# A change to a kernel

A Trainium2 kernel in raw Bass. Each change is traced through the code before it is run; then its result is given, and at the end why.

## The inputs

From the reference program:

~~~python
kernel_name = 'mk_rec_standalone_d1_rec_r8_06926e'
_drawn_inputs = setup_inputs
def setup_inputs(seed: int=0):
    np.random.seed(seed)
    _w = jnp.asarray
    def _rec_inputs():
        import jax
        import jax.numpy as jnp
        _rk = jax.random.key(seed)
        r_inputs = -0.000292821 + 1.00034 * jax.random.normal(jax.random.fold_in(_rk, 1), (1024, 32, 64), jnp.float32)
        return r_inputs
    r_inputs = _rec_inputs()
    def _L0_rec_setup():
        import jax, jax.numpy as jnp
        import numpy as np
        B, F_SIZE, DIM = (256, 32, 64)
        LAYER_SIZES = (128, 128)
        def _cin_forward(inputs, Ws, bs):
            batch, _, dim = inputs.shape
            x0 = inputs
            h = inputs
            finals = []
            n_layers = len(Ws)
            for i in range(n_layers):
                H = h.shape[1]
                M = x0.shape[1]
                z = jnp.einsum('bhd,bmd->bhmd', h, x0).reshape(batch, H * M, dim)
                out = jnp.einsum('bcd,oc->bod', z, Ws[i]) + bs[i][None, :, None]
                out = jax.nn.relu(out)
                size = Ws[i].shape[0]
                if i != n_layers - 1:
                    h = out[:, :size // 2, :]
                    finals.append(out[:, size // 2:, :])
                else:
                    finals.append(out)
            result = jnp.concatenate(finals, axis=1)
            return jnp.sum(result, axis=-1)
        key = jax.random.key(seed)
        k1, k2, k3 = jax.random.split(key, 3)
        inputs = jax.random.normal(k1, (B, F_SIZE, DIM), dtype=jnp.float32)
        W0 = jax.random.normal(k2, (128, F_SIZE * F_SIZE), dtype=jnp.float32) * 0.03
        b0 = jnp.zeros((128,), dtype=jnp.float32)
        W1 = jax.random.normal(k3, (128, 64 * F_SIZE), dtype=jnp.float32) * 0.03
        b1 = jnp.zeros((128,), dtype=jnp.float32)
        return {'inputs': inputs, 'W0': W0, 'b0': b0, 'W1': W1, 'b1': b1}
    _L0_rec_all = _L0_rec_setup()
    _L0_rec_in = {k: v for k, v in _L0_rec_all.items() if k in ('W0', 'b0', 'W1', 'b1')}
    del _L0_rec_all
    return {'r_inputs': r_inputs, 'L0_rec_W0': _L0_rec_in['W0'], 'L0_rec_b0': _L0_rec_in['b0'], 'L0_rec_W1': _L0_rec_in['W1'], 'L0_rec_b1': _L0_rec_in['b1']}
def setup_inputs(seed=0):
    import zlib
    import numpy as np
    out = dict(_drawn_inputs(seed))
    spreads = {'L0_rec_b0': (0.0, 0.1), 'L0_rec_b1': (0.0, 0.1)}
    factors = {}
    for name, (base, spread) in spreads.items():
        noise = np.random.default_rng([zlib.crc32(name.encode()), seed]).standard_normal(out[name].shape)
        drawn = base * np.exp(spread * noise) if base else spread * noise
        out[name] = jnp.asarray(drawn.astype(out[name].dtype))
    for name, factor in factors.items():
        out[name] = (out[name] * factor).astype(out[name].dtype)
    return out
~~~

## The kernel

This version passes the check below.

~~~python
from contextlib import ExitStack
import concourse.bass as bass
from concourse import mybir
F32 = mybir.dt.float32
F32R = mybir.dt.float32r
ALU = mybir.AluOpType
ACT = mybir.ActivationFunctionType
AX_X = mybir.AxisListType.X
P = 128
N = 512
DIM = 64
BPC = N // DIM
BODY = 4
RING = 4
GPC = 5
LOADS = 5
def past(count, n):
    return not isinstance(count, int) or count >= n
def build(nc, xT, w0, w0swap, w1, wuv, sel, b0, b1, outT):
    S = xT.shape[1]
    CHUNKS = S // N
    BATCH = S // DIM
    assert CHUNKS % BODY == 0 and (BODY * GPC) % RING == 0
    with ExitStack() as ctx:
        def sb(name, shape, dt=F32):
            return ctx.enter_context(nc.sbuf_tensor(name, shape, dt))
        def sem(name):
            return ctx.enter_context(nc.semaphore(name))
        q = sb("q", [P, BODY, 4, N])
        a = sb("a", [P, BODY, N])
        uv = sb("uv", [P, BODY, 2, N])
        z = sb("z", [P, RING, 4, N])
        zuv = sb("zuv", [P, 2, N])
        w0_sb = sb("w0_sb", [P, 4, P])
        w0s_sb = sb("w0s_sb", [P, 4, P])
        w1_sb = sb("w1_sb", [P, 16, P])
        wuv_sb = sb("wuv_sb", [P, P])
        sel_sb = sb("sel_sb", [P, 4, P])
        selr = sb("selr", [P, 4, P], F32R)
        b0_sb = sb("b0_sb", [P, 1])
        b1_sb = sb("b1_sb", [P, 1])
        r0 = sb("r0", [P, 2, N])
        hs = sb("hs", [P, 2, N], F32R)
        r1 = sb("r1", [P, 2, N])
        sum0 = sb("sum0", [P, BATCH])
        sum1 = sb("sum1", [P, BATCH])
        p_ps = ctx.enter_context(nc.psum_tensor("p_ps", [P, 4, N], F32))
        out0 = ctx.enter_context(nc.psum_tensor("out0", [P, 2, N], F32))
        out1 = ctx.enter_context(nc.psum_tensor("out1", [P, 2, N], F32))
        weights_loaded = sem("weights_loaded")
        x_loaded = [sem(f"x_loaded{s}") for s in range(BODY)]
        w_ready = sem("w_ready")
        sel_ready = sem("sel_ready")
        z_ready = sem("z_ready")
        zuv_ready = sem("zuv_ready")
        group_done = sem("group_done")
        layer0_done = sem("layer0_done")
        r0_ready = sem("r0_ready")
        hh_ready = sem("hh_ready")
        hl_ready = sem("hl_ready")
        p_ready = sem("p_ready")
        r1_ready = sem("r1_ready")
        sum0_ready = sem("sum0_ready")
        sum1_ready = sem("sum1_ready")
        stored = sem("stored")
        block = ctx.enter_context(nc.Block())
        def x_rows(pattern, row, c):
            return bass.AP(xT.tensor, row * S + c * N, [[st * S, n] for st, n in pattern] + [[1, N]])
        def run(eng, chunk):
            for c in range(BODY):
                chunk(c, c)
            with eng.Fori(BODY, CHUNKS - BODY, BODY) as base:
                for k in range(BODY):
                    chunk(base + k, k)
            for k in range(BODY):
                chunk(CHUNKS - BODY + k, k)
        def group1(c, j):
            return c * GPC + 2 + j - (isinstance(c, int) and c == CHUNKS - 1)
        def slot1(c, k, j):
            return (k * GPC + 2 + j - (isinstance(c, int) and c == CHUNKS - 1)) % RING
        def visit(c):
            return c // BODY + 1
        @block.sync
        def _(sp):
            def load(c, k):
                if past(c, BODY):
                    sp.wait_ge(z_ready, (c - BODY) * GPC + 6)
                sp.dma_start(q[:, k], x_rows([(0, 16), (4, 8), (1, 4)], 0, c)).then_inc(x_loaded[k], 16)
                sp.dma_start(a[0:96, k], x_rows([(4, 3), (1, 4), (4, 8)], 4, c)).then_inc(x_loaded[k], 16)
                sp.dma_start(a[96:128, k], x_rows([(1, 4), (4, 8)], 44, c)).then_inc(x_loaded[k], 16)
                sp.dma_start(uv[:, k, 0], x_rows([(0, 8), (1, 16)], 0, c)).then_inc(x_loaded[k], 16)
                sp.dma_start(uv[:, k, 1], x_rows([(0, 2), (1, 64)], 76, c)).then_inc(x_loaded[k], 16)
            run(sp, load)
            sp.wait_ge(sum0_ready, CHUNKS)
            sp.wait_ge(sum1_ready, CHUNKS)
            sp.dma_start(outT[0:64, :], sum0[64:128, :]).then_inc(stored, 16)
            sp.dma_start(outT[64:192, :], sum1[:, :]).then_inc(stored, 16)
            sp.wait_ge(stored, 32)
        @block.scalar
        def _(act):
            for dst, src in ((w0_sb, w0), (w0s_sb, w0swap), (w1_sb, w1), (wuv_sb, wuv), (sel_sb, sel), (b0_sb, b0), (b1_sb, b1)):
                act.dma_start(dst[:], src).then_inc(weights_loaded, 16)
            act.wait_ge(weights_loaded, 7 * 16)
            nc.scalar.activation(selr[:], sel_sb[:], ACT.Copy).then_inc(sel_ready, 1)
            def relu0(c, k):
                act.wait_ge(layer0_done, c + 1)
                if past(c, 2):
                    act.wait_ge(sum0_ready, c - 1)
                    act.wait_ge(hl_ready, c - 1)
                    act.wait_ge(p_ready, c - 1)
                nc.scalar.activation(r0[:, k % 2], out0[:, k % 2], ACT.Relu, bias=b0_sb[:]).then_inc(r0_ready, 1)
                nc.scalar.activation(hs[0:64, k % 2], out0[0:64, k % 2], ACT.Relu, bias=b0_sb[0:64]).then_inc(hh_ready, 1)
            def relu1(c, k):
                act.wait_ge(group_done, group1(c, 3) + 1)
                if past(c, 2):
                    act.wait_ge(sum1_ready, c - 1)
                nc.scalar.activation(r1[:, k % 2], out1[:, k % 2], ACT.Relu, bias=b1_sb[:]).then_inc(r1_ready, 1)
            relu0(0, 0)
            def chunk(c, k):
                if past(c, 1):
                    relu1(c - 1, (k - 1) % BODY)
                if not (isinstance(c, int) and c + 1 >= CHUNKS):
                    relu0(c + 1, (k + 1) % BODY)
            run(act, chunk)
            relu1(CHUNKS - 1, BODY - 1)
        @block.vector
        def _(dve):
            dve.wait_ge(weights_loaded, 7 * 16)
            nc.vector.tensor_tensor(w0_sb[:], w0_sb[:], w0s_sb[:], ALU.add).then_inc(w_ready, 1)
            def products0(c, k, g, slot):
                dve.wait_ge(x_loaded[k], 16 * LOADS * visit(c))
                if past(g, RING):
                    dve.wait_ge(group_done, g - RING + 1)
                nc.vector.tensor_tensor(z[:, slot], a[:, k].unsqueeze(1).to_broadcast([P, 4, N]), q[:, k], ALU.mult).then_inc(z_ready, 1)
                if past(c, 2):
                    dve.wait_ge(layer0_done, c - 1)
                nc.vector.tensor_tensor(zuv[:, k % 2], uv[:, k, 0], uv[:, k, 1], ALU.mult).then_inc(zuv_ready, 1)
            def products1(c, k, j, g, slot):
                if j == 0:
                    dve.wait_ge(p_ready, c + 1)
                if past(g, RING):
                    dve.wait_ge(group_done, g - RING + 1)
                nc.vector.tensor_tensor(z[:, slot], p_ps[:], q[:, k, j].unsqueeze(1).to_broadcast([P, 4, N]), ALU.mult).then_inc(z_ready, 1)
            def low_h(c, k):
                dve.wait_ge(r0_ready, c + 1)
                dve.wait_ge(hh_ready, c + 1)
                nc.vector.tensor_tensor(hs[64:128, k % 2], r0[0:64, k % 2], hs[0:64, k % 2].bitcast(F32), ALU.subtract).then_inc(hl_ready, 1)
            def sums0(c, k):
                nc.vector.tensor_reduce(sum0[64:128, bass.ds(c * BPC, BPC)], r0[64:128, k % 2].rearrange("p (b d) -> p b d", d=DIM), AX_X, ALU.add).then_inc(sum0_ready, 1)
            def sums1(c, k):
                dve.wait_ge(r1_ready, c + 1)
                nc.vector.tensor_reduce(sum1[:, bass.ds(c * BPC, BPC)], r1[:, k % 2].rearrange("p (b d) -> p b d", d=DIM), AX_X, ALU.add).then_inc(sum1_ready, 1)
            products0(0, 0, 0, 0)
            products0(1, 1, 1, 1)
            low_h(0, 0)
            sums0(0, 0)
            def chunk(c, k):
                for j in range(4):
                    products1(c, k, j, group1(c, j), slot1(c, k, j))
                    if j == 2 and not (isinstance(c, int) and c + 1 >= CHUNKS):
                        low_h(c + 1, (k + 1) % BODY)
                if not (isinstance(c, int) and c + 1 >= CHUNKS):
                    sums0(c + 1, (k + 1) % BODY)
                if past(c, 1):
                    sums1(c - 1, (k - 1) % BODY)
                if not (isinstance(c, int) and c + 2 >= CHUNKS):
                    products0(c + 2, (k + 2) % BODY, c * GPC + 6, (k * GPC + 6) % RING)
            run(dve, chunk)
            sums1(CHUNKS - 1, BODY - 1)
        @block.tensor
        def _(pe):
            pe.wait_ge(w_ready, 1)
            pe.wait_ge(sel_ready, 1)
            def contract0(c, k, g, slot):
                if past(c, 2):
                    pe.wait_ge(r0_ready, c - 1)
                    pe.wait_ge(hh_ready, c - 1)
                pe.wait_ge(z_ready, g + 1)
                for j in range(4):
                    last = nc.tensor.matmul(out0[:, k % 2], w0_sb[:, j], z[:, slot, j], start=j == 0, stop=False)
                last.then_inc(group_done, 1)
                pe.wait_ge(zuv_ready, c + 1)
                nc.tensor.matmul(out0[:, k % 2], wuv_sb[0:64], zuv[0:64, k % 2], start=False, stop=True).then_inc(layer0_done, 1)
            def contract1(c, k, j, g, slot):
                if j == 0 and past(c, 2):
                    pe.wait_ge(r1_ready, c - 1)
                pe.wait_ge(z_ready, g + 1)
                for i in range(4):
                    last = nc.tensor.matmul(out1[:, k % 2], w1_sb[:, 4 * j + i], z[:, slot, i], start=j + i == 0, stop=j + i == 6)
                last.then_inc(group_done, 1)
            def select(c, k):
                pe.wait_ge(hl_ready, c + 1)
                pe.wait_ge(hh_ready, c + 1)
                if past(c, 1):
                    pe.wait_ge(z_ready, c * GPC + 1)
                for i in range(4):
                    last = nc.tensor.matmul(p_ps[:, i], selr[:, i], hs[:, k % 2], start=True, stop=True)
                last.then_inc(p_ready, 1)
            contract0(0, 0, 0, 0)
            contract0(1, 1, 1, 1)
            select(0, 0)
            def chunk(c, k):
                for j in range(4):
                    contract1(c, k, j, group1(c, j), slot1(c, k, j))
                    if j == 1 and not (isinstance(c, int) and c + 1 >= CHUNKS):
                        select(c + 1, (k + 1) % BODY)
                if not (isinstance(c, int) and c + 2 >= CHUNKS):
                    contract0(c + 2, (k + 2) % BODY, c * GPC + 6, (k * GPC + 6) % RING)
            run(pe, chunk)
def kernel(r_inputs, L0_rec_W0, L0_rec_b0, L0_rec_W1, L0_rec_b1):
    import numpy as np
    import concourse.bacc as bacc
    from concourse.bass_utils import run_bass_kernel_spmd
    x = np.asarray(r_inputs)
    B, M, D = x.shape
    xT = np.ascontiguousarray(np.transpose(x, (1, 0, 2))).reshape(M, B * D)
    f = np.arange(16)
    xT = np.concatenate([xT, xT[0:12], xT[16:32], xT[16:32]] + [xT[4 * (f // 4) + e] for e in range(4)], axis=0)
    s, i, mb = (t.reshape(-1) for t in np.meshgrid(np.arange(4), np.arange(4), np.arange(8), indexing="ij"))
    block = np.where(s < 3, (mb + s + 1) % 8, 4 + mb % 4)
    fa = 4 * block + i
    w0t = np.ascontiguousarray(np.asarray(L0_rec_W0).T)
    w0t = np.concatenate([w0t, np.zeros((1, 128), w0t.dtype)], axis=0)
    fq = 4 * mb[:, None] + np.arange(4)[None, :]
    w0 = w0t[fa[:, None] * 32 + fq]
    w0swap = w0t[np.where((block != mb)[:, None], fq * 32 + fa[:, None], 1024)]
    wuv = np.concatenate([w0t[f * 32 + 4 * (f // 4) + e] for e in range(4)], axis=0)
    wuv = np.concatenate([wuv, wuv], axis=0)
    w1 = np.asarray(L0_rec_W1).reshape(128, 16, 4, 8, 4).transpose(1, 3, 4, 2, 0).reshape(128, 16, 128)
    sel = np.zeros((128, 4, 128), np.float32)
    r = np.arange(128)
    for ii in range(4):
        sel[4 * (r // 8) + ii, ii, r] = 1
        sel[64 + 4 * (r // 8) + ii, ii, r] = 1
    arrays = {"xT": xT, "w0": w0, "w0swap": w0swap, "w1": w1, "wuv": wuv, "sel": sel,
              "b0": np.asarray(L0_rec_b0).reshape(128, 1), "b1": np.asarray(L0_rec_b1).reshape(128, 1)}
    arrays = {n: np.ascontiguousarray(v) for n, v in arrays.items()}
    nc = bacc.Bacc("TRN2", target_bir_lowering=False, num_devices=1)
    args = [nc.dram_tensor(n, v.shape, mybir.dt.from_np(v.dtype), kind="ExternalInput").ap() for n, v in arrays.items()]
    outT = nc.dram_tensor("outT", (192, B), F32, kind="ExternalOutput").ap()
    build(nc, *args, outT)
    res = run_bass_kernel_spmd(nc, [arrays], core_ids=[0])
    return np.ascontiguousarray(res.results[0]["outT"].T)
~~~

## The check

Each version is built for the chip and then run in the instruction-level simulator with its race detector on. The run must end, and the outputs must be finite and agree with the reference within bounds. A version can fail by a data race, a semaphore race, a deadlock, NaN or inf, wrong values, a read of memory that it has not written, or a refusal by the build. The simulator fills memory that was never written with NaN and refuses most reads of bytes that still belong to an earlier tile.

## Change 1, to the kernel above

~~~diff
--- before.py
+++ after.py
@@ -13,10 +13,18 @@
 BODY = 4
 RING = 4
 GPC = 5
-LOADS = 5
+LOADS = 7
+BY_POOL = (3, 3, 2, 3, 2)
+BY_DVE = (0, 0, 0, 0, 2)
+SPLIT = tuple(p + d for p, d in zip(BY_POOL, BY_DVE))
+NATIVE1 = [4 * j + n for j in range(4) for n in range(SPLIT[j], 4)]
+PAIRS = 40
+COPY1, COPY2, COPY3 = [(0, 0, 40)], [(40, 0, 24), (104, 24, 16)], [(64, 0, 40)]
+UVP = 3 * PAIRS
+ROW_BLOCKS, ROW_OPPOSITE, ROW_PAIRS = 4, 44, 76
 def past(count, n):
     return not isinstance(count, int) or count >= n
-def build(nc, xT, w0, w0swap, w1, wuv, sel, b0, b1, outT):
+def build(nc, xT, w0, w0swap, w1, sel, takes, b0, b1, outT):
     S = xT.shape[1]
     CHUNKS = S // N
     BATCH = S // DIM
@@ -24,35 +32,56 @@
     with ExitStack() as ctx:
         def sb(name, shape, dt=F32):
             return ctx.enter_context(nc.sbuf_tensor(name, shape, dt))
+        def ps(name, shape):
+            return ctx.enter_context(nc.psum_tensor(name, shape, F32))
         def sem(name):
             return ctx.enter_context(nc.semaphore(name))
         q = sb("q", [P, BODY, 4, N])
-        a = sb("a", [P, BODY, N])
-        uv = sb("uv", [P, BODY, 2, N])
+        auv = sb("auv", [P, 2, 3, N])
         z = sb("z", [P, RING, 4, N])
-        zuv = sb("zuv", [P, 2, N])
-        w0_sb = sb("w0_sb", [P, 4, P])
-        w0s_sb = sb("w0s_sb", [P, 4, P])
-        w1_sb = sb("w1_sb", [P, 16, P])
-        wuv_sb = sb("wuv_sb", [P, P])
-        sel_sb = sb("sel_sb", [P, 4, P])
+        zh = sb("zh", [P, RING, 4, N], F32R)
+        zl = sb("zl", [P, RING, 4, N], F32R)
+        zuv = sb("zuv", [P, N], F32R)
+        staged_w1 = z[:, RING - 2].rearrange("p s n -> p (s n)").rearrange("p (s o) -> p s o", o=P)
+        staged = z[:, RING - 1].rearrange("p s n -> p (s n)").rearrange("p (s o) -> p s o", o=P)
+        staged_w0, staged_w0swap, staged_sel = staged[:, 0:5], staged[:, 5:10], staged[:, 10:14]
+        w0f = sb("w0f", [P, 5, P])
+        w0h = sb("w0h", [P, 5, P], F32R)
+        w0l = sb("w0l", [P, 5, P], F32R)
+        wuv_low = sb("wuv_low", [P, P])
+        wuv = sb("wuv", [P, P], F32R)
+        w1f = sb("w1f", [P, max(1, len(NATIVE1)), P])
+        w1h = sb("w1h", [P, 16, P], F32R)
+        w1l = sb("w1l", [P, 16, P], F32R)
         selr = sb("selr", [P, 4, P], F32R)
+        takes_sb = sb("takes_sb", [P, 2])
         b0_sb = sb("b0_sb", [P, 1])
         b1_sb = sb("b1_sb", [P, 1])
-        r0 = sb("r0", [P, 2, N])
         hs = sb("hs", [P, 2, N], F32R)
-        r1 = sb("r1", [P, 2, N])
+        r1 = sb("r1", [P, N])
         sum0 = sb("sum0", [P, BATCH])
         sum1 = sb("sum1", [P, BATCH])
-        p_ps = ctx.enter_context(nc.psum_tensor("p_ps", [P, 4, N], F32))
-        out0 = ctx.enter_context(nc.psum_tensor("out0", [P, 2, N], F32))
-        out1 = ctx.enter_context(nc.psum_tensor("out1", [P, 2, N], F32))
-        weights_loaded = sem("weights_loaded")
+        p_ps = ps("p_ps", [P, 4, N])
+        au_ps = ps("au_ps", [P, 2, N])
+        out0 = ps("out0", [P, N])
+        out1 = ps("out1", [P, N])
+        w0_loaded = sem("w0_loaded")
+        w1_loaded = sem("w1_loaded")
         x_loaded = [sem(f"x_loaded{s}") for s in range(BODY)]
-        w_ready = sem("w_ready")
-        sel_ready = sem("sel_ready")
+        w0f_ready = sem("w0f_ready")
+        w0h_ready = sem("w0h_ready")
+        w0l_ready = sem("w0l_ready")
+        selr_ready = sem("selr_ready")
+        w1h_ready = sem("w1h_ready")
+        w1l_ready = sem("w1l_ready")
+        au_ready = sem("au_ready")
         z_ready = sem("z_ready")
-        zuv_ready = sem("zuv_ready")
+        zh_ready = sem("zh_ready")
+        zl_pool_ready = sem("zl_pool_ready")
+        zl_dve_ready = sem("zl_dve_ready")
+        uv_ready = sem("uv_ready")
+        uvh_ready = sem("uvh_ready")
+        uvl_ready = sem("uvl_ready")
         group_done = sem("group_done")
         layer0_done = sem("layer0_done")
         r0_ready = sem("r0_ready")
@@ -64,32 +93,48 @@
         sum1_ready = sem("sum1_ready")
         stored = sem("stored")
         block = ctx.enter_context(nc.Block())
-        def x_rows(pattern, row, c):
-            return bass.AP(xT.tensor, row * S + c * N, [[st * S, n] for st, n in pattern] + [[1, N]])
+        def is_last(c, n=1):
+            return isinstance(c, int) and c >= CHUNKS - n
+        def group1(c, j):
+            return c * GPC + 2 + j - is_last(c)
+        def slot1(c, k, j):
+            return (k * GPC + 2 + j - is_last(c)) % RING
+        def group0(c):
+            return c if isinstance(c, int) and c < 2 else (c - 2) * GPC + 6
+        def slot0(c, k):
+            return c % RING if isinstance(c, int) and c < 2 else ((k - 2) % BODY * GPC + 6) % RING
+        def among1(c, j, slabs):
+            has = [n > 0 for n in slabs]
+            return 2 * has[4] + c * sum(has) + sum(has[:j + 1]) - (has[4] and is_last(c))
+        def among0(c, slabs):
+            has = [n > 0 for n in slabs]
+            return (c + 1) * has[4] if isinstance(c, int) and c < 2 else 2 * has[4] + (c - 1) * sum(has)
         def run(eng, chunk):
-            for c in range(BODY):
-                chunk(c, c)
+            for k in range(BODY):
+                chunk(k, k)
             with eng.Fori(BODY, CHUNKS - BODY, BODY) as base:
                 for k in range(BODY):
                     chunk(base + k, k)
             for k in range(BODY):
                 chunk(CHUNKS - BODY + k, k)
-        def group1(c, j):
-            return c * GPC + 2 + j - (isinstance(c, int) and c == CHUNKS - 1)
-        def slot1(c, k, j):
-            return (k * GPC + 2 + j - (isinstance(c, int) and c == CHUNKS - 1)) % RING
-        def visit(c):
-            return c // BODY + 1
+        def next_(k, n=1):
+            return (k + n) % BODY
+        def x_rows(pattern, row, c):
+            return bass.AP(xT.tensor, row * S + c * N, [[step * S, n] for step, n in pattern] + [[1, N]])
         @block.sync
         def _(sp):
             def load(c, k):
                 if past(c, BODY):
                     sp.wait_ge(z_ready, (c - BODY) * GPC + 6)
+                if past(c, 2):
+                    sp.wait_ge(au_ready, c - 1)
+                    sp.wait_ge(uv_ready, c - 1)
+                sp.dma_start(auv[0:96, k % 2, 0], x_rows([(4, 3), (1, 4), (4, 8)], ROW_BLOCKS, c)).then_inc(x_loaded[k], 16)
+                sp.dma_start(auv[96:128, k % 2, 0], x_rows([(1, 4), (4, 8)], ROW_OPPOSITE, c)).then_inc(x_loaded[k], 16)
+                for first, pair, n in COPY1 + COPY2 + COPY3:
+                    sp.dma_start(auv[first:first + n, k % 2, 1:3],
+                                 x_rows([(1, n), (PAIRS, 2)], ROW_PAIRS + pair, c)).then_inc(x_loaded[k], 16)
                 sp.dma_start(q[:, k], x_rows([(0, 16), (4, 8), (1, 4)], 0, c)).then_inc(x_loaded[k], 16)
-                sp.dma_start(a[0:96, k], x_rows([(4, 3), (1, 4), (4, 8)], 4, c)).then_inc(x_loaded[k], 16)
-                sp.dma_start(a[96:128, k], x_rows([(1, 4), (4, 8)], 44, c)).then_inc(x_loaded[k], 16)
-                sp.dma_start(uv[:, k, 0], x_rows([(0, 8), (1, 16)], 0, c)).then_inc(x_loaded[k], 16)
-                sp.dma_start(uv[:, k, 1], x_rows([(0, 2), (1, 64)], 76, c)).then_inc(x_loaded[k], 16)
             run(sp, load)
             sp.wait_ge(sum0_ready, CHUNKS)
             sp.wait_ge(sum1_ready, CHUNKS)
@@ -98,114 +143,219 @@
             sp.wait_ge(stored, 32)
         @block.scalar
         def _(act):
-            for dst, src in ((w0_sb, w0), (w0s_sb, w0swap), (w1_sb, w1), (wuv_sb, wuv), (sel_sb, sel), (b0_sb, b0), (b1_sb, b1)):
-                act.dma_start(dst[:], src).then_inc(weights_loaded, 16)
-            act.wait_ge(weights_loaded, 7 * 16)
-            nc.scalar.activation(selr[:], sel_sb[:], ACT.Copy).then_inc(sel_ready, 1)
-            def relu0(c, k):
+            for dst, src in ((staged_w0, w0), (staged_w0swap, w0swap), (takes_sb[:], takes), (b0_sb[:], b0)):
+                act.dma_start(dst, src).then_inc(w0_loaded, 16)
+            for dst, src in [(staged_sel, sel), (staged_w1, w1), (b1_sb[:], b1)] + [(w1f[:, n], w1[:, slab]) for n, slab in enumerate(NATIVE1)]:
+                act.dma_start(dst, src).then_inc(w1_loaded, 16)
+            def fetch(c, k):
+                act.wait_ge(x_loaded[k], 16 * LOADS * (c // BODY + 1))
+                if past(c, 1):
+                    act.wait_ge(z_ready, group0(c - 1) + 1)
+                    act.wait_ge(uvl_ready, c)
+                nc.scalar.activation(au_ps[:], auv[:, k % 2, 0:2], ACT.Copy).then_inc(au_ready, 1)
+            def high(j, group, slot):
+                if SPLIT[j]:
+                    act.wait_ge(z_ready, group + 1)
+                    nc.scalar.activation(zh[:, slot, 0:SPLIT[j]], z[:, slot, 0:SPLIT[j]], ACT.Copy).then_inc(zh_ready, 1)
+            def high_uv(c):
+                act.wait_ge(uv_ready, c + 1)
+                if past(c, 1):
+                    act.wait_ge(layer0_done, c)
+                nc.scalar.activation(zuv[0:UVP], au_ps[0:UVP, 1], ACT.Copy).then_inc(uvh_ready, 1)
+            def relu_h(c, k):
                 act.wait_ge(layer0_done, c + 1)
+                nc.scalar.activation(out0[0:64], out0[0:64], ACT.Relu, bias=b0_sb[0:64]).then_inc(r0_ready, 1)
                 if past(c, 2):
-                    act.wait_ge(sum0_ready, c - 1)
-                    act.wait_ge(hl_ready, c - 1)
                     act.wait_ge(p_ready, c - 1)
-                nc.scalar.activation(r0[:, k % 2], out0[:, k % 2], ACT.Relu, bias=b0_sb[:]).then_inc(r0_ready, 1)
-                nc.scalar.activation(hs[0:64, k % 2], out0[0:64, k % 2], ACT.Relu, bias=b0_sb[0:64]).then_inc(hh_ready, 1)
-            def relu1(c, k):
+                act.wait_ge(r0_ready, c + 1)
+                nc.scalar.activation(hs[0:64, k % 2], out0[0:64], ACT.Copy).then_inc(hh_ready, 1)
+            def sums0(c):
+                for b in range(BPC):
+                    row = out0[64:128, b * DIM:(b + 1) * DIM]
+                    last = nc.scalar.activation(row, row, ACT.Relu, bias=b0_sb[64:128],
+                                                accum_out=sum0[64:128, bass.ds(c * BPC + b, 1)])
+                last.then_inc(sum0_ready, 1)
+            def relu1(c):
                 act.wait_ge(group_done, group1(c, 3) + 1)
-                if past(c, 2):
-                    act.wait_ge(sum1_ready, c - 1)
-                nc.scalar.activation(r1[:, k % 2], out1[:, k % 2], ACT.Relu, bias=b1_sb[:]).then_inc(r1_ready, 1)
-            relu0(0, 0)
+                if past(c, 1):
+                    act.wait_ge(sum1_ready, c)
+                nc.scalar.activation(r1[:], out1[:], ACT.Relu, bias=b1_sb[:]).then_inc(r1_ready, 1)
+            fetch(0, 0)
+            act.wait_ge(w0f_ready, 1)
+            nc.scalar.activation(w0h[:], w0f[:], ACT.Copy).then_inc(w0h_ready, 1)
+            high(4, group0(0), slot0(0, 0))
+            high_uv(0)
+            act.wait_ge(w1_loaded, (3 + len(NATIVE1)) * 16)
+            nc.scalar.activation(selr[:], staged_sel, ACT.Copy).then_inc(selr_ready, 1)
+            nc.scalar.activation(w1h[:], staged_w1, ACT.Copy).then_inc(w1h_ready, 1)
+            fetch(1, 1)
+            high(4, group0(1), slot0(1, 1))
+            relu_h(0, 0)
+            sums0(0)
+            high_uv(1)
             def chunk(c, k):
-                if past(c, 1):
-                    relu1(c - 1, (k - 1) % BODY)
-                if not (isinstance(c, int) and c + 1 >= CHUNKS):
-                    relu0(c + 1, (k + 1) % BODY)
+                high(0, group1(c, 0), slot1(c, k, 0))
+                if past(c, 1):
+                    relu1(c - 1)
+                high(1, group1(c, 1), slot1(c, k, 1))
+                if not is_last(c):
+                    relu_h(c + 1, next_(k))
+                high(2, group1(c, 2), slot1(c, k, 2))
+                if not is_last(c, 2):
+                    fetch(c + 2, next_(k, 2))
+                if not is_last(c):
+                    sums0(c + 1)
+                high(3, group1(c, 3), slot1(c, k, 3))
+                if not is_last(c, 2):
+                    high(4, group0(c + 2), slot0(c + 2, next_(k, 2)))
+                    high_uv(c + 2)
             run(act, chunk)
-            relu1(CHUNKS - 1, BODY - 1)
+            relu1(CHUNKS - 1)
+        @block.gpsimd
+        def _(pool):
+            def low(j, highs, slot):
+                if BY_POOL[j]:
+                    pool.wait_ge(zh_ready, highs)
+                    nc.gpsimd.tensor_tensor(zl[:, slot, 0:BY_POOL[j]], z[:, slot, 0:BY_POOL[j]],
+                                            zh[:, slot, 0:BY_POOL[j]].bitcast(F32), ALU.subtract).then_inc(zl_pool_ready, 1)
+            low(4, among0(0, SPLIT), slot0(0, 0))
+            low(4, among0(1, SPLIT), slot0(1, 1))
+            def chunk(c, k):
+                for j in range(4):
+                    low(j, among1(c, j, SPLIT), slot1(c, k, j))
+                if not is_last(c, 2):
+                    low(4, among0(c + 2, SPLIT), slot0(c + 2, next_(k, 2)))
+            run(pool, chunk)
         @block.vector
         def _(dve):
-            dve.wait_ge(weights_loaded, 7 * 16)
-            nc.vector.tensor_tensor(w0_sb[:], w0_sb[:], w0s_sb[:], ALU.add).then_inc(w_ready, 1)
-            def products0(c, k, g, slot):
-                dve.wait_ge(x_loaded[k], 16 * LOADS * visit(c))
-                if past(g, RING):
-                    dve.wait_ge(group_done, g - RING + 1)
-                nc.vector.tensor_tensor(z[:, slot], a[:, k].unsqueeze(1).to_broadcast([P, 4, N]), q[:, k], ALU.mult).then_inc(z_ready, 1)
+            def products0(c, k):
+                slot = slot0(c, k)
+                dve.wait_ge(x_loaded[k], 16 * LOADS * (c // BODY + 1))
+                dve.wait_ge(au_ready, c + 1)
                 if past(c, 2):
-                    dve.wait_ge(layer0_done, c - 1)
-                nc.vector.tensor_tensor(zuv[:, k % 2], uv[:, k, 0], uv[:, k, 1], ALU.mult).then_inc(zuv_ready, 1)
-            def products1(c, k, j, g, slot):
+                    dve.wait_ge(group_done, group0(c) - RING + 1)
+                nc.vector.tensor_tensor(z[:, slot], au_ps[:, 0].unsqueeze(1).to_broadcast([P, 4, N]), q[:, k], ALU.mult).then_inc(z_ready, 1)
+            def products_uv(k):
+                nc.vector.tensor_tensor(au_ps[0:UVP, 1], au_ps[0:UVP, 1], auv[0:UVP, k % 2, 2], ALU.mult).then_inc(uv_ready, 1)
+            def products1(c, k, j):
+                slot = slot1(c, k, j)
                 if j == 0:
                     dve.wait_ge(p_ready, c + 1)
-                if past(g, RING):
-                    dve.wait_ge(group_done, g - RING + 1)
+                if past(group1(c, j), RING):
+                    dve.wait_ge(group_done, group1(c, j) - RING + 1)
                 nc.vector.tensor_tensor(z[:, slot], p_ps[:], q[:, k, j].unsqueeze(1).to_broadcast([P, 4, N]), ALU.mult).then_inc(z_ready, 1)
+            def low(j, highs, slot):
+                if BY_DVE[j]:
+                    dve.wait_ge(zh_ready, highs)
+                    some = slice(BY_POOL[j], SPLIT[j])
+                    nc.vector.tensor_tensor(zl[:, slot, some], z[:, slot, some], zh[:, slot, some].bitcast(F32), ALU.subtract).then_inc(zl_dve_ready, 1)
+            def low_uv(c):
+                dve.wait_ge(uvh_ready, c + 1)
+                nc.vector.tensor_tensor(zuv[64:64 + PAIRS], au_ps[64:64 + PAIRS, 1], zuv[64:64 + PAIRS].bitcast(F32), ALU.subtract).then_inc(uvl_ready, 1)
             def low_h(c, k):
-                dve.wait_ge(r0_ready, c + 1)
                 dve.wait_ge(hh_ready, c + 1)
-                nc.vector.tensor_tensor(hs[64:128, k % 2], r0[0:64, k % 2], hs[0:64, k % 2].bitcast(F32), ALU.subtract).then_inc(hl_ready, 1)
-            def sums0(c, k):
-                nc.vector.tensor_reduce(sum0[64:128, bass.ds(c * BPC, BPC)], r0[64:128, k % 2].rearrange("p (b d) -> p b d", d=DIM), AX_X, ALU.add).then_inc(sum0_ready, 1)
-            def sums1(c, k):
+                nc.vector.tensor_tensor(hs[64:128, k % 2], out0[0:64], hs[0:64, k % 2].bitcast(F32), ALU.subtract).then_inc(hl_ready, 1)
+            def sums1(c):
                 dve.wait_ge(r1_ready, c + 1)
-                nc.vector.tensor_reduce(sum1[:, bass.ds(c * BPC, BPC)], r1[:, k % 2].rearrange("p (b d) -> p b d", d=DIM), AX_X, ALU.add).then_inc(sum1_ready, 1)
-            products0(0, 0, 0, 0)
-            products0(1, 1, 1, 1)
+                nc.vector.tensor_reduce(sum1[:, bass.ds(c * BPC, BPC)], r1[:].rearrange("p (b d) -> p b d", d=DIM), AX_X, ALU.add).then_inc(sum1_ready, 1)
+            dve.wait_ge(w0_loaded, 4 * 16)
+            nc.vector.tensor_tensor(w0f[:], staged_w0, staged_w0swap, ALU.add).then_inc(w0f_ready, 1)
+            products0(0, 0)
+            products_uv(0)
+            dve.wait_ge(w0h_ready, 1)
+            nc.vector.tensor_tensor(w0l[:], w0f[:], w0h[:].bitcast(F32), ALU.subtract).then_inc(w0l_ready, 1)
+            dve.wait_ge(w0l_ready, 1)
+            nc.vector.tensor_scalar(wuv_low[:], w0l[:, 4].bitcast(F32), takes_sb[:, 1:2], None, ALU.mult).then_inc(w0l_ready, 1)
+            dve.wait_ge(w0l_ready, 2)
+            nc.vector.scalar_tensor_tensor(wuv[:], w0h[:, 4].bitcast(F32), takes_sb[:, 0:1], wuv_low[:], ALU.mult, ALU.add).then_inc(w0l_ready, 1)
+            low(4, among0(0, SPLIT), slot0(0, 0))
+            low_uv(0)
+            products0(1, 1)
+            products_uv(1)
+            dve.wait_ge(w1h_ready, 1)
+            nc.vector.tensor_tensor(w1l[:], staged_w1, w1h[:].bitcast(F32), ALU.subtract).then_inc(w1l_ready, 1)
             low_h(0, 0)
-            sums0(0, 0)
+            dve.wait_ge(w1l_ready, 1)
+            dve.wait_ge(selr_ready, 1)
             def chunk(c, k):
-                for j in range(4):
-                    products1(c, k, j, group1(c, j), slot1(c, k, j))
-                    if j == 2 and not (isinstance(c, int) and c + 1 >= CHUNKS):
-                        low_h(c + 1, (k + 1) % BODY)
-                if not (isinstance(c, int) and c + 1 >= CHUNKS):
-                    sums0(c + 1, (k + 1) % BODY)
-                if past(c, 1):
-                    sums1(c - 1, (k - 1) % BODY)
-                if not (isinstance(c, int) and c + 2 >= CHUNKS):
-                    products0(c + 2, (k + 2) % BODY, c * GPC + 6, (k * GPC + 6) % RING)
+                products1(c, k, 0)
+                if not is_last(c):
+                    low(4, among0(c + 1, SPLIT), slot0(c + 1, next_(k)))
+                    low_uv(c + 1)
+                products1(c, k, 1)
+                low(0, among1(c, 0, SPLIT), slot1(c, k, 0))
+                products1(c, k, 2)
+                low(1, among1(c, 1, SPLIT), slot1(c, k, 1))
+                products1(c, k, 3)
+                low(2, among1(c, 2, SPLIT), slot1(c, k, 2))
+                if not is_last(c):
+                    low_h(c + 1, next_(k))
+                if past(c, 1):
+                    sums1(c - 1)
+                if not is_last(c, 2):
+                    products0(c + 2, next_(k, 2))
+                    products_uv(k)
+                low(3, among1(c, 3, SPLIT), slot1(c, k, 3))
             run(dve, chunk)
-            sums1(CHUNKS - 1, BODY - 1)
+            sums1(CHUNKS - 1)
         @block.tensor
         def _(pe):
-            pe.wait_ge(w_ready, 1)
-            pe.wait_ge(sel_ready, 1)
-            def contract0(c, k, g, slot):
-                if past(c, 2):
-                    pe.wait_ge(r0_ready, c - 1)
-                    pe.wait_ge(hh_ready, c - 1)
-                pe.wait_ge(z_ready, g + 1)
-                for j in range(4):
-                    last = nc.tensor.matmul(out0[:, k % 2], w0_sb[:, j], z[:, slot, j], start=j == 0, stop=False)
+            def contract(out, slot, j, among, opens, closes, wf, wh, wl):
+                if SPLIT[j]:
+                    pe.wait_ge(zh_ready, among(SPLIT))
+                for n in range(SPLIT[j]):
+                    nc.tensor.matmul(out, wh(n), zh[:, slot, n], start=opens and n == 0, stop=False)
+                    last = nc.tensor.matmul(out, wl(n), zh[:, slot, n], start=False, stop=False)
+                for n in range(SPLIT[j], 4):
+                    last = nc.tensor.matmul(out, wf(n), z[:, slot, n], start=opens and n == 0, stop=closes and n == 3 and not SPLIT[j])
+                if BY_DVE[j]:
+                    pe.wait_ge(zl_dve_ready, among(BY_DVE))
+                if BY_POOL[j]:
+                    pe.wait_ge(zl_pool_ready, among(BY_POOL))
+                for n in range(SPLIT[j]):
+                    last = nc.tensor.matmul(out, wh(n), zl[:, slot, n], start=False, stop=closes and n == SPLIT[j] - 1)
                 last.then_inc(group_done, 1)
-                pe.wait_ge(zuv_ready, c + 1)
-                nc.tensor.matmul(out0[:, k % 2], wuv_sb[0:64], zuv[0:64, k % 2], start=False, stop=True).then_inc(layer0_done, 1)
-            def contract1(c, k, j, g, slot):
-                if j == 0 and past(c, 2):
-                    pe.wait_ge(r1_ready, c - 1)
-                pe.wait_ge(z_ready, g + 1)
-                for i in range(4):
-                    last = nc.tensor.matmul(out1[:, k % 2], w1_sb[:, 4 * j + i], z[:, slot, i], start=j + i == 0, stop=j + i == 6)
-                last.then_inc(group_done, 1)
+            def contract0(c, k):
+                if past(c, 1):
+                    pe.wait_ge(hl_ready, c)
+                    pe.wait_ge(sum0_ready, c)
+                pe.wait_ge(z_ready, group0(c) + 1)
+                contract(out0[:], slot0(c, k), 4, lambda slabs: among0(c, slabs), True, False,
+                         lambda n: w0f[:, n], lambda n: w0h[:, n], lambda n: w0l[:, n])
+                pe.wait_ge(uvh_ready, c + 1)
+                pe.wait_ge(uvl_ready, c + 1)
+                nc.tensor.matmul(out0[:], wuv[0:UVP], zuv[0:UVP], start=False, stop=True).then_inc(layer0_done, 1)
+            def contract1(c, k, j):
+                if j == 0 and past(c, 1):
+                    pe.wait_ge(r1_ready, c)
+                pe.wait_ge(z_ready, group1(c, j) + 1)
+                contract(out1[:], slot1(c, k, j), j, lambda slabs: among1(c, j, slabs), j == 0, j == 3,
+                         lambda n: w1f[:, NATIVE1.index(4 * j + n)], lambda n: w1h[:, 4 * j + n], lambda n: w1l[:, 4 * j + n])
             def select(c, k):
                 pe.wait_ge(hl_ready, c + 1)
-                pe.wait_ge(hh_ready, c + 1)
-                if past(c, 1):
-                    pe.wait_ge(z_ready, c * GPC + 1)
+                if past(c, 1):
+                    pe.wait_ge(z_ready, group1(c - 1, 3) + 1)
                 for i in range(4):
                     last = nc.tensor.matmul(p_ps[:, i], selr[:, i], hs[:, k % 2], start=True, stop=True)
                 last.then_inc(p_ready, 1)
-            contract0(0, 0, 0, 0)
-            contract0(1, 1, 1, 1)
+            pe.wait_ge(w0h_ready, 1)
+            pe.wait_ge(w0l_ready, 3)
+            contract0(0, 0)
+            pe.wait_ge(selr_ready, 1)
             select(0, 0)
+            contract0(1, 1)
+            pe.wait_ge(w1_loaded, (3 + len(NATIVE1)) * 16)
+            pe.wait_ge(w1h_ready, 1)
+            pe.wait_ge(w1l_ready, 1)
             def chunk(c, k):
-                for j in range(4):
-                    contract1(c, k, j, group1(c, j), slot1(c, k, j))
-                    if j == 1 and not (isinstance(c, int) and c + 1 >= CHUNKS):
-                        select(c + 1, (k + 1) % BODY)
-                if not (isinstance(c, int) and c + 2 >= CHUNKS):
-                    contract0(c + 2, (k + 2) % BODY, c * GPC + 6, (k * GPC + 6) % RING)
+                contract1(c, k, 0)
+                contract1(c, k, 1)
+                if not is_last(c):
+                    select(c + 1, next_(k))
+                contract1(c, k, 2)
+                contract1(c, k, 3)
+                if not is_last(c, 2):
+                    contract0(c + 2, next_(k, 2))
             run(pe, chunk)
 def kernel(r_inputs, L0_rec_W0, L0_rec_b0, L0_rec_W1, L0_rec_b1):
     import numpy as np
@@ -213,30 +363,36 @@
     from concourse.bass_utils import run_bass_kernel_spmd
     x = np.asarray(r_inputs)
     B, M, D = x.shape
-    xT = np.ascontiguousarray(np.transpose(x, (1, 0, 2))).reshape(M, B * D)
-    f = np.arange(16)
-    xT = np.concatenate([xT, xT[0:12], xT[16:32], xT[16:32]] + [xT[4 * (f // 4) + e] for e in range(4)], axis=0)
+    fields = np.ascontiguousarray(np.transpose(x, (1, 0, 2))).reshape(M, B * D)
+    pairs = np.array([(4 * k + i, 4 * k + j) for k in range(4) for i in range(4) for j in range(i, 4)])
+    xT = np.concatenate([fields, fields[0:12], fields[16:32], fields[16:32], fields[pairs[:, 0]], fields[pairs[:, 1]]], axis=0)
     s, i, mb = (t.reshape(-1) for t in np.meshgrid(np.arange(4), np.arange(4), np.arange(8), indexing="ij"))
     block = np.where(s < 3, (mb + s + 1) % 8, 4 + mb % 4)
-    fa = 4 * block + i
-    w0t = np.ascontiguousarray(np.asarray(L0_rec_W0).T)
-    w0t = np.concatenate([w0t, np.zeros((1, 128), w0t.dtype)], axis=0)
+    fa = (4 * block + i)[:, None]
     fq = 4 * mb[:, None] + np.arange(4)[None, :]
-    w0 = w0t[fa[:, None] * 32 + fq]
-    w0swap = w0t[np.where((block != mb)[:, None], fq * 32 + fa[:, None], 1024)]
-    wuv = np.concatenate([w0t[f * 32 + 4 * (f // 4) + e] for e in range(4)], axis=0)
-    wuv = np.concatenate([wuv, wuv], axis=0)
+    w0t = np.concatenate([np.asarray(L0_rec_W0).T, np.zeros((1, 128), np.float32)], axis=0)
+    rows = np.full((P, 5), 1024)
+    swapped = np.full((P, 5), 1024)
+    rows[:, 0:4] = fa * 32 + fq
+    swapped[:, 0:4] = np.where(block[:, None] != mb[:, None], fq * 32 + fa, 1024)
+    takes = np.zeros((P, 2), np.float32)
+    for part, copy in ((0, COPY1), (1, COPY2), (0, COPY3)):
+        for first, pair, n in copy:
+            u, v = pairs[pair:pair + n, 0], pairs[pair:pair + n, 1]
+            rows[first:first + n, 4] = u * 32 + v
+            swapped[first:first + n, 4] = np.where(u != v, v * 32 + u, 1024)
+            takes[first:first + n, part] = 1
     w1 = np.asarray(L0_rec_W1).reshape(128, 16, 4, 8, 4).transpose(1, 3, 4, 2, 0).reshape(128, 16, 128)
-    sel = np.zeros((128, 4, 128), np.float32)
-    r = np.arange(128)
-    for ii in range(4):
-        sel[4 * (r // 8) + ii, ii, r] = 1
-        sel[64 + 4 * (r // 8) + ii, ii, r] = 1
-    arrays = {"xT": xT, "w0": w0, "w0swap": w0swap, "w1": w1, "wuv": wuv, "sel": sel,
+    sel = np.zeros((P, 4, P), np.float32)
+    r = np.arange(P)
+    for n in range(4):
+        sel[4 * (r // 8) + n, n, r] = 1
+        sel[64 + 4 * (r // 8) + n, n, r] = 1
+    arrays = {"xT": xT, "w0": w0t[rows], "w0swap": w0t[swapped], "w1": w1, "sel": sel, "takes": takes,
               "b0": np.asarray(L0_rec_b0).reshape(128, 1), "b1": np.asarray(L0_rec_b1).reshape(128, 1)}
-    arrays = {n: np.ascontiguousarray(v) for n, v in arrays.items()}
+    arrays = {name: np.ascontiguousarray(a) for name, a in arrays.items()}
     nc = bacc.Bacc("TRN2", target_bir_lowering=False, num_devices=1)
-    args = [nc.dram_tensor(n, v.shape, mybir.dt.from_np(v.dtype), kind="ExternalInput").ap() for n, v in arrays.items()]
+    args = [nc.dram_tensor(name, a.shape, mybir.dt.from_np(a.dtype), kind="ExternalInput").ap() for name, a in arrays.items()]
     outT = nc.dram_tensor("outT", (192, B), F32, kind="ExternalOutput").ap()
     build(nc, *args, outT)
     res = run_bass_kernel_spmd(nc, [arrays], core_ids=[0])
~~~

### Trace

1. Hunks in order.
 - Constants: `LOADS = 7`, `BY_POOL = (3,3,2,3,2)`, `BY_DVE = (0,0,0,0,2)`, so `SPLIT = (3,3,2,3,4)`; `NATIVE1 = [3, 7, 10, 11, 15]`; `UVP = 120`.
 - Buffers: `auv` two deep, `zh`, `zl`, one-deep `zuv`, `r1`, `out0`, `out1`; new `au_ps`; weights staged in z slots 2 and 3.
 - Semaphores: split per producer. Helpers `group0`, `slot0`, `among0`, `among1`.
 - Sync: seven loads per chunk. Scalar: `fetch`, `high`, `high_uv`, `relu_h`, `sums0` with `accum_out`. New GpSimd block. Vector: lows, `products_uv`. Tensor: three-term product.
 - Host: new pair rows, `takes`, five-slab w0.

2. Space. PSUM: p_ps 4 banks, au_ps 2, out0 1, out1 1, total 8 of 8. SBUF in bytes per partition: q 32768, auv 12288, z 32768, zh 32768, zl 32768, zuv 2048, w0f/h/l 7680, wuv_low and wuv 1024, w1f 2560, w1h/w1l 16384, selr 2048, takes and biases 16, hs 4096, r1 2048. BATCH is 1024 (S = 65536, CHUNKS = 128), so sum0 and sum1 take 8192. The total is 189456, about 185 KiB, below 208.

3. Load counts. COPY1+2+3 gives 1+2+1 = 4 transfers, plus two for a and one for q: 7 = LOADS. Rows: 32+12+16+16 = 76 = ROW_PAIRS, and 40+40 pair rows follow. Copy 1 covers partitions 0-39, copy 2 covers 40-63 and 104-119, copy 3 covers 64-103. Together they cover 0-119, so UVP = 120 is fully written.

4. Staging. `staged_w1` is slot 2: 2048 floats = 16×128. Slot 3 holds 5+5+4 = 14 slabs. Slot 2 is first written by `products1(0,0)` with group 2, slot 2, after `w1l_ready` and `selr_ready` waits by the vector engine. w1h reads staged_w1 on scalar; `w1h_ready` was waited on. Slot 3's w0 readers are the vector add, ended before w0f_ready; `selr_ready` covers sel. Vector waits on `w0l_ready` 1 and 2 in order; w0f is ready by the wait on w0h_ready, which follows w0f. w1f's loads are waited by PE. b1 and w1f are covered by 3+5 = 8 transfers ×16. The `w0_loaded` wait is 64 on vector only; scalar's use of b0 in `relu_h` comes after `w0f_ready`, which is transitive. takes likewise is ordered.

5. Group numbers. group0: 0, 1, then (c-2)*5+6: 6, 11. group1(0,j) = 2..5, group1(1,j) = 7..10, group0(3) = 11. Last chunk c=127: 635+2-1 = 636, since group0(127)=631, group1(126,·)=632..635, then 636..639. Slots: group0(2)=6, slot 2; `slot0(2,2)` = (0+6)%4 = 2. slot0(3,3) = 11%4 = 3. slot0(4,0): k-2 = -2 %4 = 2, 16%4 = 0, group 16, slot 0. Consistent.

6. Counts among. SPLIT has all five, sum 5: among1(c,j) = 2+5c+j+1 - last. Scalar highs in order: 4(0), 4(1), then chunk 0's j0..3 as 3..6, then high(4) for c=2 as 7. among0(2) = 2+5 = 7. Good. among1(1,0) = 8. Last: 2+635+1-1 = 637; chunk 126 had among1(126,3)=636. Good. BY_DVE: among0(0)=1, among0(1)=2, among0(2) = 2+1 = 3: right. BY_POOL is nonzero throughout and matches SPLIT. DVE lows on j 0..3 do nothing.

7. zuv legality. `low_uv` writes zuv[64:104], reading au_ps[64:104] and zuv[64:104]. Start partition 64 with 40 partitions is within 64..127. One PSUM operand and one SBUF. `products_uv` reads au_ps and auv: one PSUM input. `high_uv` writes 0..119. `low_h` reads out0[0:64] (PSUM) and hs[0:64], writes hs[64:128]. `fetch` writes au_ps[:] over two banks, fp32 with 1024 free elements: a copy, legal within the 4K free limit. It reads auv[:, k%2, 0:2] on 128 partitions, but partitions 120-127 of slab 1 are not written by any load: COPY covers 0-119 only. Slab 0 is full on 128. So does `fetch` read unwritten bytes?

8. Test it. Partitions 120-127, `auv[120:128, s, 1]`: writers are the four COPY transfers only. first+n values: 40, 64, 120, 104. No memset exists. `nc.scalar.activation(au_ps[:], auv[:, k % 2, 0:2], ACT.Copy)` takes all 128 partitions. It therefore reads 8 partitions × 2 KiB never written, which the simulator holds as NaN. Downstream, `products_uv`, `high_uv`, `low_uv` and the matmul use `[0:UVP]`, so the NaN would never reach an output, yet it is read and copied into au_ps[120:128, 1]. The check names "a read of memory that it has not written" as a failure. This occurs in the first scalar compute instruction, `fetch(0, 0)`, on every schedule.

9. Semaphore order at the same place. `x_loaded[0]` waits 112 = 7×16 for visit 1. Load of c=4 into the same semaphore waits for `z_ready` ≥ 6, which follows products0(0), so no mixture of increments. Load c=2 waits au_ready 1 and uv_ready 1: fetch 0 and products_uv 0 are done with auv slot 0. Closed.

10. au_ps reuse. fetch(c) waits z_ready group0(c-1)+1 and uvl_ready c: products0(c-1) and low_uv(c-1) are done; low_uv follows high_uv. `products_uv(k)` in the chunk receives k rather than k+2, but (k+2)%2 equals k%2. It follows products0's au_ready wait. Closed.

11. out0 single bank. contract0(c) waits hl_ready c and sum0_ready c. Scalar's `sums0` works on quadrants 2-3 while `low_h` reads quadrants 0-1: different quadrants. relu_h(c) in place waits layer0_done, then the copy waits r0_ready. sums0 writes disjoint columns per b. sum0_ready only on the last accumulation; scalar is FIFO.

12. Deadlock by hand, chunk 0. Vector: products1(0,0) needs p_ready 1 from select(0,0), after hl_ready 1, after hh 1. Then low(4,1) needs zh 2, low_uv(1) needs uvh 2, which needs layer0_done 1. PE contract0(1) follows. products1(0,2), group 4, needs group_done 1; products1(0,3), group 5, needs 2. Scalar `high(1)` precedes relu_h(1), needing layer0_done 2, met. fetch(2) needs z_ready 2 and uvl 2, met. high(3) needs z 6. Vector low_h(1) needs hh 2, met. products0(2) needs group_done 3, au 3, met. select(1) waits z_ready 6, met before contract1(0,2) runs; groups 4 and 5 use slots freed by groups 0 and 1, and product 5 (slot 1) does not need group 4. No cycle.

13. zh slot reuse: high(group g) waits z_ready g+1, and that product waited group_done g-3, so PE finished with the slot; pool's earlier read precedes it through zl. zl likewise. Closing flag at j=3: split 3, `stop` at n=2 of zl. Closed.

14. Ranking. Counts, slots, space, orders and the cycle check all close. The one fault certain on every schedule is the unwritten read of `auv[120:128, 0, 1]` by `fetch(0, 0)`. Because that memory holds NaN and the read itself carries it into au_ps, the first sign may be reported as a NaN met on the way or as an unwritten read; the direct description is the latter. The forecast is failure at the first fetch, with a smaller possibility that NaN on the way is the reported form.

Verdict before the run: it reads memory that it has not written, or goes out of bounds (chance of passing: 8 in 100).

### Result

The version read memory that it had not written, or went out of bounds.

~~~text
RuntimeError: Attempt to read data for sbuf tensor auv (id: 7) accessed memory that's partially uninitialized
~~~

## Trying a fix

Steps 7 and 8 found this fault. The message names `auv` as partially uninitialized: `fetch` takes all 128 partitions of slab 1, while the COPY loads end at UVP = 120. The repair must limit slab 1 to `[0:UVP]` and keep slab 0 at 128 partitions, without changing the `au_ready` counts.

~~~diff
--- before.py
+++ after.py
@@ -153,5 +153,6 @@
                     act.wait_ge(z_ready, group0(c - 1) + 1)
                     act.wait_ge(uvl_ready, c)
-                nc.scalar.activation(au_ps[:], auv[:, k % 2, 0:2], ACT.Copy).then_inc(au_ready, 1)
+                nc.scalar.activation(au_ps[:, 0], auv[:, k % 2, 0], ACT.Copy)
+                nc.scalar.activation(au_ps[0:UVP, 1], auv[0:UVP, k % 2, 1], ACT.Copy).then_inc(au_ready, 1)
             def high(j, group, slot):
                 if SPLIT[j]:
~~~

Slab 0 is loaded on all 128 partitions and slab 1 on 0 to 119, so each copy now reads only written bytes; every reader of `au_ps` bank 1 stops at `UVP`. One `au_ready` per fetch remains, on the second copy, relying on ScalarE's in-order completion as `sums0` does. Space and counts are unchanged. The main risk is a later fault the first fetch hid, perhaps in `accum_out` or in the shared `out0` bank. Chance of passing: 77 in 100.

The patched version passed the check.

The run confirms that bounding slab 1 at `UVP` cures the fault for the check; the patched version was not run on a chip. No wait was added. It gives up the single copy over both slabs: each `fetch` now issues two activations. "The repair must limit slab 1 to `[0:UVP]`" is too strong: defining partitions 120–127 of slab 1, in both slots of `auv`, before the fetches read them is another way to mend it.

## Why change 1 failed

The deciding rule is the check's own: an `ACT.Copy` activation like the one in `fetch` may not read memory that was never written, even where nothing uses the values afterwards. Before the change, the `uv` loads `[(0, 8), (1, 16)]` and `[(0, 2), (1, 64)]` each filled 128 partitions.

By the code a chip's results would not be harmed (not run): the stray values reach only `au_ps[120:128, 1]`, and `products_uv`, `high_uv`, `low_uv` and the closing matmul stay inside `0:UVP`.

On a chip. Only the checker objects to this; by the code and the pages no harm to the result on a chip follows (not run).

The trace in hindsight. Step 8 decided it, on the coverage that step 3 had recorded. The result settles step 14's doubt over the reported form: the unwritten read came first, not a NaN. The stop came at a read of `auv`, so the failing run does not settle steps 10–13. The patched version keeps the waits and slots they discuss, and its pass supports them in the simulator only. No step rested on left-out lines.

To carry over. When a change packs a partial-height operand beside a full-height one in one buffer and reads both with a single full-partition instruction, add up the partitions each slab's loads write and compare them with the read. A later restriction to the valid rows does not excuse the earlier read in this check.
